# A change to a kernel

A Trainium2 kernel in raw Bass. Each change is traced through the code before it is run; then its result is given, and at the end why.

## The inputs

From the reference program:

~~~python
kernel_name = 'mk_xattn_seq_d4_seqx_r4_5b8101'
~~~

The reference program's inputs, by name, type and shape:

~~~text
x: float32 [32, 128, 256]
ctx_1024: float32 [32, 128, 256]
mask_SxS2_ik0: int32 [128, 128]
mask_Bx1x1xS2_if1: int32 [32, 1, 1, 128]
L0_xattn_Wq1: float32 [16, 256, 16]
L0_xattn_Wk1: float32 [16, 256, 16]
L0_xattn_Wv1: float32 [16, 256, 16]
L0_xattn_Wq2: float32 [16, 256, 16]
L0_xattn_Wk2: float32 [16, 256, 16]
L0_xattn_Wv2: float32 [16, 256, 16]
L0_xattn_ln1_g: float32 [256]
L0_xattn_ln1_b: float32 [256]
L0_xattn_ln2_g: float32 [256]
L0_xattn_ln2_b: float32 [256]
L0_xattn_ln3_g: float32 [256]
L0_xattn_ln3_b: float32 [256]
L0_xattn_fc1_w: float32 [256, 256]
L0_xattn_fc1_b: float32 [256]
L0_xattn_fc2_w: float32 [256, 256]
L0_xattn_fc2_b: float32 [256]
L1_xattn_self_wq: float32 [256, 256]
L1_xattn_self_bq: float32 [256]
L1_xattn_self_wk: float32 [256, 256]
L1_xattn_self_bk: float32 [256]
L1_xattn_self_wv: float32 [256, 256]
L1_xattn_self_bv: float32 [256]
L1_xattn_self_wo: float32 [256, 256]
L1_xattn_self_bo: float32 [256]
L1_xattn_cross_wq: float32 [256, 256]
L1_xattn_cross_bq: float32 [256]
L1_xattn_cross_wk: float32 [256, 256]
L1_xattn_cross_bk: float32 [256]
L1_xattn_cross_wv: float32 [256, 256]
L1_xattn_cross_bv: float32 [256]
L1_xattn_cross_wo: float32 [256, 256]
L1_xattn_cross_bo: float32 [256]
L1_xattn_ff_w1: float32 [256, 1024]
L1_xattn_ff_b1: float32 [1024]
L1_xattn_ff_w2: float32 [1024, 256]
L1_xattn_ff_b2: float32 [256]
L1_xattn_n1_g: float32 [256]
L1_xattn_n1_b: float32 [256]
L1_xattn_n2_g: float32 [256]
L1_xattn_n2_b: float32 [256]
L1_xattn_n3_g: float32 [256]
L1_xattn_n3_b: float32 [256]
L2_xattn_Wq: float32 [256, 1024]
L2_xattn_bq: float32 [1024]
L2_xattn_Wk: float32 [256, 1024]
L2_xattn_bk: float32 [1024]
L2_xattn_Wv: float32 [256, 1024]
L2_xattn_bv: float32 [1024]
L2_xattn_Wo: float32 [1024, 256]
L2_xattn_bo: float32 [256]
L2_xattn_gamma: float32 [256]
L2_xattn_beta: float32 [256]
L3_xattn_W_qkv: float32 [768, 256]
L3_xattn_b_qkv: float32 [768]
L3_xattn_W_o: float32 [256, 256]
L3_xattn_b_o: float32 [256]
L3_xattn_ln_gamma: float32 [256]
L3_xattn_ln_beta: float32 [256]
~~~

## The kernel

This version passes the check below. Parts that the changes do not touch are left out, as marked.

~~~python
from contextlib import ExitStack
import numpy as np
import concourse.bass as bass
from concourse import mybir
ALU = mybir.AluOpType
ACT = mybir.ActivationFunctionType
AX_X = mybir.AxisListType.X
F32 = mybir.dt.float32
F32R = mybir.dt.float32r
BF16 = mybir.dt.bfloat16
I32 = mybir.dt.int32
P = 128
BATCH, SEQ, D, HEADS = 32, 128, 256, 16
KC = D // P
DK, DK2 = 16, 64
FF0, FF1 = 256, 1024
LANES = 8
ROUNDS = BATCH // LANES
ATTS = 6
SLOTS = BATCH * ATTS
HU = HEADS // 2
TILES = 4
BIG = 2.0 ** 100
EPS = 1e-5
WIDE = 4
MASKED_BY_LENGTH = (0, 1)
NO_OUT_WEIGHT = (0, 1)
MASKED_AFTER_EXP = ()
WEIGHTS = [("q0", D), ("k0", D), ("v0", D), ("q1", D), ("k1", D), ("v1", D), ("f0", FF0), ("g0", D),
           ("q2", D), ("k2", D), ("v2", D), ("o2", D), ("q3", D), ("k3", D), ("v3", D), ("o3", D),
           ("f1", FF1), ("g1", D), ("q4", HEADS * DK2), ("k4", HEADS * DK2), ("v4", HEADS * DK2), ("o4", D),
           ("q5", D), ("k5", D), ("v5", D), ("o5", D)]
W_ROWS = {"g1": FF1, "o4": HEADS * DK2}
COLUMN_BIASES = [("f0", FF0), ("q2", D), ("k2", D), ("q3", D), ("k3", D), ("f1", FF1),
                 ("q4", HEADS * DK2), ("k4", HEADS * DK2), ("v4", HEADS * DK2), ("q5", D), ("k5", D)]
ROWS = [("ln0g", D), ("ln0b", D), ("ln1g", D), ("ln1b", D), ("lnfg", D), ("lnfb", D), ("g0", D),
        ("v2", D), ("o2", D), ("ln2g", D), ("ln2b", D), ("v3", D), ("o3", D), ("ln3g", D), ("ln3b", D),
        ("g1", D), ("lnhg", D), ("lnhb", D), ("o4", D), ("ln4g", D), ("ln4b", D),
        ("v5", D), ("o5", D), ("ln5g", D), ("ln5b", D)]
ROWS_EARLY = 7
def offsets(parts, width=lambda n: n):
    at, out = 0, {}
    for name, n in parts:
        out[name] = at
        at += width(n)
    return out, at
W_AT, W_COLS = {}, 0
for _name, _n in WEIGHTS:
    W_AT[_name] = W_COLS
    W_COLS += W_ROWS.get(_name, D) // P * _n
CB_AT, CB_COLS = offsets(COLUMN_BIASES, lambda n: n // P)
ROW_AT, ROW_COLS = offsets(ROWS)
CONSTS = [("ident", P), ("causal", P), ("khead", 4), ("qhead", HU), ("iota", P)]
C_AT, C_COLS = offsets(CONSTS)
LN_OF = {("att", 0): "ln0", ("att", 1): "ln1", ("ff", 1): "lnf", ("att", 2): "ln2", ("att", 3): "ln3",
         ("ff", 3): "lnh", ("att", 4): "ln4", ("att", 5): "ln5"}
XT_FOR_ATT = [0, 1, 3, 4, 6, 7]
XT_FOR_FF = {1: 2, 3: 5}
XT_AFTER = [None, ("att", 0), ("att", 1), ("ff", 1), ("att", 2), ("att", 3), ("ff", 3), ("att", 4)]
ADDED_AFTER_XT = {2: "g0", 3: "o2", 4: "o3", 5: "g1", 6: "o4", 7: "o5"}
def att(n):
    return n // LANES % ATTS
def batch(n):
    return n // (LANES * ATTS) * LANES + n % LANES
def slot(b, a):
    return b // LANES * LANES * ATTS + a * LANES + b % LANES
def wide(n):
    return att(n) == WIDE
NARROW = dict(XT=-1.2, TM=-1.5, SM=-1.25, K=-0.92, Q=-0.86, L=-0.42, V=0.3, CT=0.4, MT=0.86, PV=2.66, E1=3.2,
              E2=3.54, E3=3.74, XF=4.4, F1=4.62, F2=4.9, seen0=-1.15, seen1=3.66, keys=-0.88, q0=-0.78,
              mask_row=-0.3, residual=3.3, LN=3.4, T=1.5, H=0.5, rXT=0.03, rCT=0.03, rK=0.03, rQ=0.03, rL=0.03,
              rV=0.03, rMT=0.03, rPV=0.03, rE1=0.03, rE2=0.03, rE3=0.03, rF1=0.03, rF2=0.03, max=0.12, exp=0.12,
              LNe=0.25, LN3=0.06, LNf=0.05, rXF=0.03)
OWN = {0: dict(XT=-1.456, rXT=-0.187, seen0=-1.418, CT=2.116, rCT=0.016, K=-1.012, rK=-0.393, keys=-0.654, Q=-0.714,
               rQ=-0.106, V=-0.33, rV=0.231, q0=-0.946, L=-0.448, rL=0.15, max=0.108, exp=0.005, MT=1.188, rMT=-0.048,
               PV=2.498, rPV=-0.2, E1=2.71, rE1=0.054, residual=2.874, LN=3.452, LNe=0.548, seen1=4.56),
       1: dict(XT=-1.496, rXT=0.293, TM=-2.964, SM=-2.156, K=-1.388, rK=0.258, keys=-1.056, Q=-0.622, rQ=-0.086,
               V=-0.098, rV=0.06, q0=-0.946, L=-0.404, rL=0.064, max=0.068, exp=0.226, MT=1.15, rMT=0.134, PV=2.428,
               rPV=-0.036, E1=2.926, rE1=-0.03, residual=2.9, LN=3.476, LNe=0.448, XF=3.948, rXF=0.12, F1=4.42,
               rF1=-0.006, F2=4.798, rF2=-0.042, LNf=0.08),
       2: dict(XT=-2.306, rXT=0.12, K=-1.158, rK=0.088, keys=-0.592, Q=-0.682, rQ=0.01, V=-0.288, rV=-0.152, max=-0.02,
               exp=0.084, MT=1.006, rMT=0.026, PV=2.482, rPV=-0.032, E1=2.784, rE1=-0.04, E2=3.368, rE2=0.036, E3=4.26,
               rE3=0.034, LN3=0.054, LNe=0.11),
       3: dict(F2=5.282, XT=-2.294, rXT=0.009, mask_row=-1.232, K=-1.694, rK=0.074, keys=-0.238, Q=-0.936, rQ=0.046,
               V=-0.098, rV=-0.33, max=-0.03, exp=0.086, MT=1.064, rMT=-0.186, PV=2.418, rPV=-0.036, E1=2.676, rE1=0.01,
               E2=3.248, rE2=-0.02, E3=4.086, rE3=0.063, LN3=0.1, LNe=0.096, XF=4.61, rXF=-0.124, F1=4.958, rF1=0.003,
               rF2=0.119, LNf=0.746),
       5: dict(XT=-2.382, rXT=-0.084, K=-1.208, rK=0.156, keys=-0.784, Q=-0.834, rQ=-0.028, V=1.292, rV=0.06, max=0.144,
               exp=-0.035, MT=1.076, rMT=0.01, PV=2.316, rPV=-0.134, E1=2.89, rE1=-0.006, E2=3.074, rE2=-0.022, E3=3.694,
               rE3=0.021, LN3=0.242, LNe=0.528)}
BROAD = dict(XT=-1.398, Q=-0.354, Q1=0.142, K=-0.678, K1=0.284, S=0.028, S1=0.458, V=1.158, V1=0.912, TP=1.068,
             TP1=1.23, PV=1.352, PV1=1.512, E3=2.14, sums=0.676, sums1=1.146, scale=0.57, scale1=1.186,
             rXT=-0.138, rK=0.122, rQ=0.206, rV=0.074, rTP=-0.046, rPV=-0.025, max=0.12, exp=0.267, rE3=0.052,
             LNe=0.618, LN3=0.122, rK1=0.136, rQ1=-0.034, rV1=0.108, rTP1=-0.008, rPV1=0.274, max1=0.24,
             exp1=0.422)
SETUP = {"ln1b": ("BT", "ln1b"), "f0": ("BC", "f0"), "lnfb": ("BT", "lnfb"), "q2": ("BC", "q2"), "k2": ("BC", "k2"),
         "v2": ("BV", "v2"), "wide bias": ("wide bias", "v4"), "o4": ("BV", "o4")}
SETUP_AT = [(9.13, "ln1b"), (9.43, "f0"), (10.13, "lnfb"), (10.43, "q2"), (10.73, "k2"), (11.13, "v2"),
            (11.63, "wide bias"), (11.93, "o4")]
def scaled_by_act(norm):
    return att(norm[1]) == 1
def at_of(a):
    return BROAD if a == WIDE else {**NARROW, **OWN[a]}
def make_orders():
    orders = {"PE": [], "ACT": [], "DVE": [], "POOL": [], "SP": []}
    def put(engine, at, *item):
        orders[engine].append((round(at * 1000), item))
    def tile(at, reader, behind, *item):
        put("PE", at, *item)
        put(reader, at + behind, *item)
    def norm(at, end, what, n):
        put("DVE", at, "LN", what, n)
        put("POOL", at + 0.01, "rstd", what, n)
        if scaled_by_act((what, n)):
            put("ACT", at + end, "LN end", what, n)
        else:
            put("DVE", at + end, "LN end", what, n)
    steps = {}
    for n in range(SLOTS):
        a, b, o = att(n), batch(n), at_of(att(n))
        tile(n + o["XT"], "ACT", o["rXT"], "XT", XT_FOR_ATT[a], b)
        if XT_FOR_ATT[a] in ADDED_AFTER_XT:
            put("POOL", n + o["XT"] + 0.15, "add", XT_FOR_ATT[a], b)
        if a == WIDE:
            for h, t in enumerate(("", "1")):
                u = 2 * n + h
                tile(n + o["Q" + t], "ACT", o["rQ" + t], "Q", n, h)
                tile(n + o["K" + t], "DVE", o["rK" + t], "K", n, h)
                tile(n + o["V" + t], "DVE", o["rV" + t], "V", n, h)
                put("PE", n + o["S" + t], "S", u)
                put("DVE", n + o["S" + t] + o["max" + t], "max", u)
                put("ACT", n + o["S" + t] + o["exp" + t], "exp", u)
                put("DVE", n + o["sums" + t], "sums", u)
                put("POOL", n + o["scale" + t], "scale", u)
                for r in range(2):
                    tile(n + o["TP" + t] + 0.01 * r, "ACT", o["rTP" + t], "TP", u, r)
                tile(n + o["PV" + t], "ACT", o["rPV" + t], "PVW", u)
            tile(n + o["E3"], "DVE", o["rE3"], "E3", n)
            norm(n + o["E3"] + o["LN3"], o["LNe"], "att", n)
            continue
        if a == 0:
            put("DVE", n + o["seen0"], "seen0", b)
            put("POOL", n + o["seen0"] + 0.02, "seen0", b)
            tile(n + o["CT"], "ACT", o["rCT"], "CT", b)
        if a == 1:
            put("POOL", n + o["TM"], "token mask", n)
            tile(n + o["SM"], "DVE", 0.03, "SM", n)
        if a == 3:
# ... lines 149 to 186 left out
    for at, name in SETUP_AT:
# ... lines 188 to 191 left out
    for at, parts in steps.items():
# ... lines 193 to 200 left out
ORDER = make_orders()
ON_TILES = {"BT", "BC", "BV", "XT", "CT", "SM", "K", "Q", "V", "L", "MT", "PV", "PVW", "E1", "E2", "E3", "F1", "F2", "TP"}
def pick(engine, kinds):
    return [it for it in ORDER[engine] if it[0] in kinds]
def scored(step_part):
    out = []
    for it in ORDER["PE"]:
        if it[0] == "ST" and it[step_part] is not None:
            out.append(it[step_part])
        elif it[0] == "S" and step_part == 1:
            out.append(it[1])
    return out
def score_bank_users():
    users = ([], [])
    for it in ORDER["PE"]:
        if it[0] == "ST":
            for part, u in zip(("S", "T"), it[1:]):
                if u is not None:
                    users[u % 2].append((part, u))
        elif it[0] == "S":
            users[it[1] % 2].append(("W", it[1]))
    return {user: (line[i - 1] if i else None) for line in users for i, user in enumerate(line)}
INDEX = {
    "tile": pick("PE", ON_TILES),
# ... lines 225 to 250 left out
AT = {k: {key: i for i, key in enumerate(v)} for k, v in INDEX.items()}
BANK_BEFORE = score_bank_users()
assert INDEX["norm"] == INDEX["rstd"] and INDEX["length"] == INDEX["q0"]
assert INDEX["norm_end"] == [key for key in INDEX["norm"] if not scaled_by_act(key)]
assert INDEX["norm_act"] == [key for key in INDEX["norm"] if scaled_by_act(key)]
assert INDEX["narrow"] == INDEX["keys"] == INDEX["e1"]
def last_on_pe():
    last = {}
    for it in INDEX["tile"]:
        if it[0] in ("Q", "K", "V"):
            a = att(it[1])
            if it[0] == "Q" or a in (0, 2):
                last[(XT_FOR_ATT[a], batch(it[1]))] = it
        elif it[0] == "F1":
            last[(XT_FOR_FF[att(it[1])], batch(it[1]))] = it
    return last
XT_LAST = last_on_pe()
FOLDED = {it[1]: i + 1 for i, it in enumerate(pick("DVE", {"BC"}))}
def place_probabilities(count):
# ... lines 270 to 272 left out
    for it in ORDER["ACT"]:
        if it[0] == "exp":
            n = it[1] // 2
            key, until = ("exp", it[1]), ("TP", it[1], 1) if wide(n) else ("PV", n)
        elif it[0] == "TP" and it[2] == 0:
            key, until = ("turned", it[1]), ("PVW", it[1])
        else:
# ... lines 280 to 284 left out
P_HOME, P_FREED_BY = place_probabilities(4)
def build(nc, x, ctx_in, mask_ss, mask_bs, weights, col_bias, row_vec, consts, out):
    with ExitStack() as stack:
        def sb(name, shape, dt=F32):
            return stack.enter_context(nc.sbuf_tensor(name, shape, dt))
        def ring(count, name, shape, dt=F32):
            return [sb(f"{name}{i}", shape, dt) for i in range(count)]
        def sem(name):
            return stack.enter_context(nc.semaphore(name))
        W = sb("W", [P, W_COLS])
        RV = sb("RV", [P, ROW_COLS])
        CB = sb("CB", [P, CB_COLS])
# ... lines 297 to 304 left out
        X, CT = ring(LANES, "X", [P, D]), ring(LANES, "CT", [P, D])
        seen0, seen1 = ring(LANES, "seen0_", [P, 1]), ring(LANES, "seen1_", [P, 1])
        c_in, CmT = ring(2, "c_in", [P, D]), ring(2, "CmT", [P, D])
        XT = ring(4, "XT", [P, D])
# ... lines 309 to 311 left out
        OT = ring(3, "OT", [P, 4 * P])
        O, OnT, Y, xc = ring(1, "O", [P, D]), ring(1, "OnT", [P, D]), ring(1, "Y", [P, D]), ring(2, "xc", [P, D])
        H = sb("H", [P, FF1])
        Qw, Kw, V64 = sb("Qw", [P, 4 * P]), sb("Kw", [P, 4 * P]), ring(2, "V64_", [P, 4 * P])
        nmax, nmax_w = ring(2, "nmax", [P, P]), ring(2, "nmax_w", [P, HU])
        q0 = ring(2, "q0_", [P, 2, P])
# ... lines 318 to 325 left out
        SC = [stack.enter_context(nc.psum_tensor(f"SC{i}", [P, 1024], F32)) for i in range(2)]
        M = [stack.enter_context(nc.psum_tensor(f"M{i}", [P, 512], F32)) for i in range(TILES)]
# ... lines 328 to 353 left out
        def weight(name, k, a, b):
            n = dict(WEIGHTS)[name]
            return W[:, W_AT[name] + k * n + a:W_AT[name] + k * n + b]
        def row(name, n=D):
            return RV[:, ROW_AT[name]:ROW_AT[name] + n]
        def bias(name, c):
            return CB[:, CB_AT[name] + c:CB_AT[name] + c + 1]
        def done(kind, key):
            return AT[kind][key] + 1
        def waiter(eng):
            passed = {}
            def once(s, value):
                if passed.get(s, 0) < value:
                    eng.wait_ge(s, value)
                    passed[s] = value
            return once
        def tile_of(it):
            return M[AT["tile"][it] % TILES]
        def on_ring(buffers, kind, key):
            return buffers[AT[kind][key] % len(buffers)]
        def lane(b):
            return b % LANES
        def heads(mask):
            return mask.unsqueeze(1).to_broadcast([mask.shape[0], 4, P])
        def whole(i):
            return Pr[3][:, i * 64:(i + 1) * 64].bitcast(BF16)
        def beta_t(name, k):
            at = {"ln1b": 0, "lnfb": D}[name] + k * P
            return Kw[:, at:at + P]
        def chunks(ap):
            return ap.rearrange("p (c t) -> p c t", t=P)
        block = stack.enter_context(nc.Block())
        @block.sync
        def _(sp):
            once = waiter(sp)
            def load_x(b):
                sp.dma_start(X[lane(b)][:, :], x[b, :, :]).then_inc(x_loaded[lane(b)], 16)
            def load_weight(name):
                rows, n = W_ROWS.get(name, D), dict(WEIGHTS)[name]
                dst = W[:, W_AT[name]:W_AT[name] + rows // P * n].rearrange("p (k n) -> p k n", n=n)
                sp.dma_start(dst, weights[name].rearrange("(k p) n -> p k n", p=P)).then_inc(w_in[name], 16)
            def load_context(b):
                sp.dma_start(c_in[b % 2][:, :], ctx_in[b, :, :]).then_inc(c_loaded[b % 2], 16)
# ... lines 397 to 433 left out
        def _(pe):
            once = waiter(pe)
            def evicted(it):
                if it in AT["tile_act"]:
                    once(tile_act, done("tile_act", it))
                else:
                    once(tile_dve, done("tile_dve", it))
            def free_tile(it):
                i = AT["tile"][it]
                if i >= TILES - 1:
                    once(ready_dve, 1)
                if i >= TILES:
                    evicted(INDEX["tile"][i - TILES])
            def free_scores(part, u):
                before = BANK_BEFORE[(part, u)]
                if before is None:
                    return
                if before[0] == "S":
                    pe.wait_ge(maxima, done("max", before[1]))
                else:
                    pe.wait_ge(probs, done("exp", before[1]))
            def product(dst, lhsTs, rhss):
                for k, (a, b) in enumerate(zip(lhsTs, rhss)):
                    last = pe.matmul(dst, a, b, start=(k == 0), stop=(k == len(lhsTs) - 1))
                return last
            def turn(dst, src, n):
                for i in range(n):
                    last = pe.transpose(dst[:, i * P:(i + 1) * P], src[:, i * P:(i + 1) * P], ident[:, :])
                return last
            def by_weight(it, name, src, tiles, first=0):
                once(w_in[name], 16)
                for j in range(tiles):
                    m = (first + j) * P
                    last = product(tile_of(it)[:, j * P:(j + 1) * P],
                                   [weight(name, k, m, m + P) for k in range(KC)],
                                   [src[:, k * P:(k + 1) * P] for k in range(KC)])
                last.then_inc(tile_full, 1)
            def by_tokens(it, name, parts, n, at=0):
                once(w_in[name], 16)
                product(tile_of(it)[:, 0:n], parts,
                        [weight(name, k, at, at + n) for k in range(len(parts))]).then_inc(tile_full, 1)
            def split(src, count):
                return [src[:, k * P:(k + 1) * P] for k in range(count)]
            def mask_table(u):
                return None if u is None else {0: causal_t, 2: mask_ss_t}.get(att(u // 2))
            def blocks(i):
                return ident_b[32 * i:32 * i + 32, 32 * i:32 * i + 32]
            def all_masks(s_u, t_u):
                parts = []
                for u, first in ((s_u, 0), (t_u, 2)):
                    if mask_table(u) is not None:
                        parts += [(mask_table(u), SC[u % 2], e, first + e) for e in range(2)]
                for j in range(4):
                    for table, bank, e, i in parts:
                        pe.matmul(bank[32 * j:32 * j + 32, e * 512:(e + 1) * 512], blocks(i),
                                  heads(table[32 * i:32 * i + 32, j, :]), start=True, stop=False, skip_group_check=True)
            def score_products(u):
                n, h = u // 2, u % 2
                q, k = on_ring(Qx, "narrow", n), on_ring(Kx, "narrow", n)
                lines = []
                for e in (2 * h, 2 * h + 1):
                    line, bank = [], SC[h][:, e % 2 * 512:(e % 2 + 1) * 512]
                    rows, one = slice(32 * e, 32 * e + 32), slice(32 * e, 32 * e + 1)
                    if att(n) == 3:
                        m = mask_row[batch(n) % 3]
                        line.append((bank, ones_b[one, :], heads(m[one, :])))
                    for j in range(4):
                        half_of, c = j // 2, j % 2
                        line.append((bank[:, j * P:(j + 1) * P], q[rows, half_of, c * P:(c + 1) * P],
                                     k[rows, half_of, c * P:(c + 1) * P]))
                    lines.append(line)
                return lines
            def turned_products(u):
                n, h = u // 2, u % 2
                q, k = on_ring(Qx, "narrow", n), on_ring(Kx, "narrow", n)
                lines = []
                for e in (2 * h, 2 * h + 1):
                    rows, bank = slice(32 * e, 32 * e + 32), SC[h][:, e % 2 * 512:(e % 2 + 1) * 512]
                    lines.append([(bank[:, j * P:(j + 1) * P], k[rows, j // 2, j % 2 * P:(j % 2 + 1) * P],
                                   q[rows, j // 2, j % 2 * P:(j % 2 + 1) * P]) for j in range(4)])
                return lines
            def make_tables():
                once(ready_act, 1)
                pe.wait_ge(bias_done, 1)
                pe.transpose(M[TILES - 1][:, 0:BATCH], Pr[2][0:BATCH, P:2 * P],
                             ident[0:BATCH, 0:BATCH]).then_inc(masks_turned, 1)
                pe.wait_ge(mask_whole, 1)
                for which in range(2):
                    mask, bank = whole(which), SC[0][:, which * 512:(which + 1) * 512]
                    for j in range(4):
                        for i in range(4):
                            rows = [ident_b[:, 32 * j:32 * j + 32], mask] if i < 2 else [mask[:, 32 * j:32 * j + 32], ident_b[:, :]]
                            last = pe.matmul(bank[32 * i:32 * i + 32, j * P:(j + 1) * P], rows[0], rows[1], start=True,
                                             stop=True, skip_group_check=True)
                last.then_inc(causal_turned, 1)
            for step, it in enumerate(ORDER["PE"]):
                if step == 3:
                    make_tables()
                kind = it[0]
                if kind in ON_TILES:
                    free_tile(it)
                if kind == "XT":
                    _, j, b = it
                    once(ready_act, 1)
                    key = XT_AFTER[j] and (XT_AFTER[j][0], slot(b, XT_AFTER[j][1]))
                    if key is None:
                        pe.wait_ge(x_loaded[lane(b)], 16 * (b // LANES + 1))
                    elif scaled_by_act(key):
                        pe.wait_ge(normed_act, done("norm_act", key))
                    else:
                        pe.wait_ge(normed, done("norm_end", key))
                    turn(tile_of(it), X[lane(b)], KC).then_inc(tile_full, 1)
                elif kind == "CT":
                    b = it[1]
                    pe.wait_ge(c_loaded[b % 2], 16 * (b // 2 + 1))
                    turn(tile_of(it), c_in[b % 2], KC).then_inc(tile_full, 1)
                elif kind == "BT":
                    once(rows_in, 16)
                    turn(tile_of(it), row(it[1]), KC).then_inc(tile_full, 1)
                elif kind == "BC":
                    name = it[1]
                    once(w_in[name], 16)
                    evicted(("BT", "ln1b" if name == "f0" else "lnfb"))
                    for j in range(KC):
                        last = product(tile_of(it)[:, j:j + 1], [weight(name, k, j * P, (j + 1) * P) for k in range(KC)],
                                       [beta_t("ln1b" if name == "f0" else "lnfb", k)[:, 0:1] for k in range(KC)])
                    last.then_inc(tile_full, 1)
                elif kind == "BV":
                    if it[1] == "v2":
                        evicted(("BT", "lnfb"))
                        by_tokens(it, "v2", [beta_t("lnfb", k) for k in range(KC)], D)
                    else:
                        pe.wait_ge(wide_bias, 1)
                        by_tokens(it, "o4", split(Qw, 4) + split(H, 4), D)
                elif kind == "SM":
                    n = it[1]
                    once(ready_dve, 1)
                    pe.wait_ge(diag_done, done("batch", batch(n)))
                    pe.matmul(tile_of(it)[:, 0:P], ones_b[:, :], seen_diag[batch(n) % 2][:, :], start=True,
                              stop=True).then_inc(tile_full, 1)
                elif kind in ("K", "V"):
                    _, n, c = it
                    a, b = att(n), batch(n)
                    if a in (0, 2):
                        evicted(("XT", XT_FOR_ATT[a], b))
                        src = on_ring(XT, "xt", (XT_FOR_ATT[a], b))
                    elif a == 1:
                        evicted(("SM", n))
                        src = CmT[b % 2]
                    else:
                        evicted(("CT", b))
                        src = CT[lane(b)]
                    if kind == "K":
                        by_weight(it, f"k{a}", src, 4 if a == WIDE else 2, 4 * c)
                    else:
                        by_tokens(it, f"v{a}", split(src, KC), 512 if a == WIDE else D, 512 * c)
                elif kind == "Q":
                    _, n, c = it
                    a, b = att(n), batch(n)
                    evicted(("XT", XT_FOR_ATT[a], b))
                    by_weight(it, f"q{a}", on_ring(XT, "xt", (XT_FOR_ATT[a], b)), 4 if a == WIDE else 2, 4 * c)
                elif kind == "L":
                    n = it[1]
                    pe.wait_ge(q0_done, done("q0", n))
                    evicted(("K", n, 0))
                    k, q = on_ring(K, "narrow", n), on_ring(q0, "q0", n)
                    product(tile_of(it)[:, 0:P], [q[:, c, :] for c in range(KC)],
                            split(k, KC)).then_inc(tile_full, 1)
                elif kind == "ST":
                    _, s_u, t_u = it
                    once(tables_done, 1)
                    s_lines, t_lines, filled = [], [], {}
                    if s_u is not None:
                        free_scores("S", s_u)
                    if t_u is not None:
                        free_scores("T", t_u)
                    all_masks(s_u, t_u)
                    if s_u is not None:
                        n = s_u // 2
                        evicted(("Q", n, 0))
                        once(keys_done, done("keys", n))
                        if att(n) in MASKED_BY_LENGTH:
                            once(len_done, done("length", n))
                        if att(n) == 3:
                            pe.wait_ge(mask_done, done("batch", batch(n)))
                        s_lines = score_products(s_u)
                    if t_u is not None:
                        evicted(("MT", t_u // 2))
                        t_lines = turned_products(t_u)
                    starts = [mask_table(s_u) is None] * len(s_lines) + [mask_table(t_u) is None] * len(t_lines)
                    lines = s_lines + t_lines
                    for i in range(max(len(line) for line in lines)):
                        for at, (line, starting) in enumerate(zip(lines, starts)):
                            if i < len(line):
                                dst, lhsT, rhs = line[i]
                                filled[at] = pe.matmul(dst, lhsT, rhs, start=(starting and i == 0),
                                                       stop=(i == len(line) - 1), skip_group_check=True)
                                if i == len(line) - 1 and at == 1 and s_lines:
                                    filled[at].then_inc(s_scores, 1)
                                if i == len(line) - 1 and at == len(lines) - 1 and t_lines:
                                    filled[at].then_inc(t_scores, 1)
                elif kind == "S":
                    u = it[1]
                    n, h = u // 2, u % 2
                    free_scores("W", u)
                    evicted(("Q", n, h))
                    evicted(("K", n, h))
                    for t in range(4):
                        for r in range(2):
                            rows, cols = slice(64 * r, 64 * r + 64), slice(t * P, (t + 1) * P)
                            last = pe.matmul(SC[h][:, r * 512 + t * P:r * 512 + (t + 1) * P], Qw[rows, cols],
                                             Kw[rows, cols], start=True, stop=True, skip_group_check=True)
                    last.then_inc(s_scores, 1)
                elif kind == "MT":
                    n = it[1]
                    pe.wait_ge(maxima, done("max", 2 * n + 1))
                    turn(tile_of(it), on_ring(nmax, "narrow", n), 1).then_inc(tile_full, 1)
                elif kind == "PV":
                    n = it[1]
                    if att(n) in MASKED_AFTER_EXP:
                        pe.wait_ge(masked, done("masked", 2 * n + 1))
                    else:
                        pe.wait_ge(probs, done("exp", 2 * n + 1))
                    evicted(("V", n, 0))
                    for b in range(4):
                        p = Pr[P_HOME[("exp", 2 * n + b % 2)]]
                        for t in range(4):
                            at = (t // 2 * 4 + (1 - t % 2) * 2 + b // 2) * P
                            last = pe.matmul(tile_of(it)[32 * t:32 * t + 32, b * P:(b + 1) * P],
                                             on_ring(V16, "narrow", n)[:, 4 * b + t, :], p[:, at:at + P], start=True,
                                             stop=True, skip_group_check=True)
                    last.then_inc(tile_full, 1)
                elif kind == "TP":
                    _, u, r = it
                    pe.wait_ge(wide_norm, done("wide", u))
                    turn(tile_of(it), Pr[P_HOME[("exp", u)]][:, r * 512:(r + 1) * 512], 4).then_inc(tile_full, 1)
                elif kind == "PVW":
                    u = it[1]
                    n, h = u // 2, u % 2
                    evicted(("TP", u, 1))
                    evicted(("V", n, h))
                    p = Pr[P_HOME[("turned", u)]]
                    for t in range(4):
                        for r in range(2):
                            i = 2 * t + r
                            last = pe.matmul(tile_of(it)[64 * r:64 * r + 64, t * P:(t + 1) * P],
                                             V64[h][:, i * DK2:(i + 1) * DK2],
                                             p[:, r * 512 + t * P:r * 512 + (t + 1) * P], start=True, stop=True,
                                             skip_group_check=True)
                    last.then_inc(tile_full, 1)
                elif kind == "E1":
                    n = it[1]
                    evicted(("PV", n))
                    turn(tile_of(it), on_ring(OT, "context", ("PV", n)), 4).then_inc(tile_full, 1)
                elif kind == "E2":
                    n = it[1]
                    evicted(("E1", n))
                    turn(tile_of(it), on_ring(O, "e1", n), KC).then_inc(tile_full, 1)
                elif kind == "E3":
                    n = it[1]
                    a = att(n)
                    if a == WIDE:
                        evicted(("PVW", 2 * n + 1))
                        parts = [part for h in range(2)
                                 for part in split(on_ring(OT, "context", ("PVW", 2 * n + h)), 4)]
                    else:
                        evicted(("E2", n))
                        parts = split(on_ring(OnT, "e2", n), KC)
                    by_tokens(it, f"o{a}", parts, D)
                elif kind == "F1":
                    _, n, c = it
                    a, b = att(n), batch(n)
                    evicted(("XT", XT_FOR_FF[a], b))
                    src = on_ring(XT, "xt", (XT_FOR_FF[a], b))
                    if a == 1:
                        by_weight(it, "f0", src, FF0 // P)
                    else:
                        by_weight(it, "f1", src, 4, 4 * c)
                elif kind == "F2":
                    n = it[1]
                    a = att(n)
                    evicted(("F1", n, 0 if a == 1 else 1))
                    by_tokens(it, "g0" if a == 1 else "g1", split(H, (FF0 if a == 1 else FF1) // P), D)
        @block.scalar
        def _(act):
            once = waiter(act)
            act.wait_ge(consts_in, 16)
            at = C_AT["ident"]
            act.activation(ident[:, :], Pr[0][:, at:at + P], ACT.Copy)
            act.activation(ident_b[:, :], Pr[0][:, at:at + P], ACT.Copy)
            at = C_AT["causal"]
            act.activation(whole(1), Pr[0][:, at:at + P], ACT.Copy).then_inc(ready_act, 1)
            def keep_tables():
                act.wait_ge(causal_turned, 1)
                for i, table in enumerate((mask_ss_t, causal_t)):
                    last = act.activation(chunks(table[:, :, :].rearrange("p j n -> p (j n)")),
                                          chunks(SC[0][:, i * 512:(i + 1) * 512]), ACT.Copy)
                last.then_inc(tables_done, 1)
                act.wait_ge(cols_in, 16)
            for step, it in enumerate(ORDER["ACT"]):
                if step == 3:
                    keep_tables()
                kind = it[0]
                if kind in ON_TILES:
                    act.wait_ge(tile_full, done("tile", it))
                if kind == "XT":
                    _, j, b = it
                    i = AT["xt"][(j, b)]
                    if i >= len(XT):
                        act.wait_ge(tile_full, done("tile", XT_LAST[INDEX["xt"][i - len(XT)]]))
                    act.activation(XT[i % len(XT)][:, :], tile_of(it)[:, 0:D], ACT.Copy).then_inc(tile_act, 1)
                elif kind == "CT":
                    b = it[1]
                    if b >= LANES:
                        act.wait_ge(tile_full, done("tile", ("V", slot(b - LANES, 5), 0)))
                    act.activation(CT[lane(b)][:, :], tile_of(it)[:, 0:D], ACT.Copy).then_inc(tile_act, 1)
                elif kind == "LN end":
                    _, what, n = it
                    key = (what, n)
                    act.wait_ge(centred, done("norm", key))
                    act.wait_ge(rstd_done, done("norm", key))
                    act.activation(X[lane(batch(n))][:, :], on_ring(xc, "norm", key)[:, :], ACT.Copy,
                                   scale=on_ring(rstd, "norm", key)[:, 0:1]).then_inc(normed_act, 1)
                elif kind == "K":
                    n = it[1]
                    a, k = att(n), on_ring(K, "narrow", n)
                    i = AT["narrow"][n]
                    if i >= len(K):
                        before = INDEX["narrow"][i - len(K)]
                        act.wait_ge(keys_done, done("keys", before))
                        if att(before) in MASKED_BY_LENGTH:
                            act.wait_ge(tile_full, done("tile", ("L", before)))
                    if a in (0, 1):
                        last = act.activation(k[:, :], tile_of(it)[:, 0:D], ACT.Copy)
                    else:
                        if a == 2:
                            once(bias_folded, FOLDED["k2"])
                        for c in range(KC):
                            last = act.activation(k[:, c * P:(c + 1) * P], tile_of(it)[:, c * P:(c + 1) * P],
                                                  ACT.Identity, bias=bias(f"k{a}", c))
                    last.then_inc(tile_act, 1)
                elif kind == "Q":
                    _, n, h = it
                    a = att(n)
                    once(scales_done, 1)
                    if a == WIDE:
                        i = AT["s_unit"][2 * n + h]
                        before = [u for u in INDEX["s_unit"][max(0, i - 3):i] if wide(u // 2)]
                        if before:
                            act.wait_ge(s_scores, done("s_unit", before[-1]))
                        for t in range(4):
                            last = act.activation(Qw[:, t * P:(t + 1) * P], tile_of(it)[:, t * P:(t + 1) * P],
                                                  ACT.Identity, bias=bias("q4", 4 * h + t), scale=DK2 ** -0.5)
                        last.then_inc(tile_act, 1)
                        continue
                    i, q = AT["narrow"][n], on_ring(Qx, "narrow", n)
                    if a == 2:
                        once(bias_folded, FOLDED["q2"])
                    if i >= len(Qx):
                        act.wait_ge(t_scores, done("t_unit", 2 * INDEX["narrow"][i - len(Qx)] + 1))
                    which = {0: 0, 1: 0, 2: 1, 3: 2, 5: 3}[a]
                    for half_of in range(2):
                        for c in range(KC):
                            last = act.activation(q[:, half_of, c * P:(c + 1) * P], tile_of(it)[:, c * P:(c + 1) * P],
                                                  ACT.Identity, bias=q_bias[:, which, c, half_of:half_of + 1],
                                                  scale=q_scale[:, half_of:half_of + 1])
                    last.then_inc(tile_act, 1)
                elif kind == "V":
                    n = it[1]
                    i, v = AT["narrow"][n], on_ring(V16, "narrow", n)
                    if i >= 3:
                        act.wait_ge(tile_full, done("tile", ("PV", INDEX["narrow"][i - 3])))
                    act.activation(v[:, :, 0:DK], tile_of(it)[:, 0:D].rearrange("p (h d) -> p h d", d=DK),
                                   ACT.Copy).then_inc(tile_act, 1)
                elif kind == "exp":
                    u = it[1]
                    p, freed_by = Pr[P_HOME[("exp", u)]], P_FREED_BY[("exp", u)]
                    if freed_by is not None:
                        act.wait_ge(tile_full, done("tile", freed_by))
                    if wide(u // 2):
# ... lines 814 to 826 left out
                elif kind == "TP":
                    _, u, r = it
                    p, freed_by = Pr[P_HOME[("turned", u)]], P_FREED_BY[("turned", u)]
                    if freed_by is not None:
                        act.wait_ge(tile_full, done("tile", freed_by))
                    act.activation(p[:, r * 512:(r + 1) * 512], tile_of(it)[:, :], ACT.Copy).then_inc(tile_act, 1)
                elif kind in ("PV", "PVW"):
                    i, o = AT["context"][it], on_ring(OT, "context", it)
                    if i >= len(OT):
                        before = INDEX["context"][i - len(OT)]
                        act.wait_ge(tile_full, done("tile", ("E1", before[1]) if before[0] == "PV" else ("E3", before[1] // 2)))
                    act.activation(o[:, :], tile_of(it)[:, :], ACT.Copy).then_inc(tile_act, 1)
                elif kind == "E2":
                    n = it[1]
                    i = AT["e2"][n]
                    if i >= len(OnT):
                        act.wait_ge(tile_full, done("tile", ("E3", INDEX["e2"][i - len(OnT)])))
                    act.activation(on_ring(OnT, "e2", n)[:, :], tile_of(it)[:, 0:D], ACT.Copy).then_inc(tile_act, 1)
                elif kind == "F1":
# ... lines 846 to 859 left out
        def _(dve):
            once = waiter(dve)
            made = iter(range(1, 99))
            def then(instruction):
                n = next(made)
                instruction.then_inc(setup, 1)
                dve.wait_ge(setup, n)
# ... lines 867 to 905 left out
            at = CB_AT["q4"]
            dve.tensor_scalar(CB[:, at:at + 8], CB[:, at:at + 8], DK2 ** -0.5, None, ALU.mult).then_inc(scales_done, 1)
            dve.wait_ge(all_masks_in, 16)
            dve.tensor_scalar(Pr[2][0:BATCH, P:2 * P], Pr[2][0:BATCH, 0:P].bitcast(I32), 0.0, -BIG, ALU.is_equal,
# ... lines 910 to 915 left out
            for it in ORDER["DVE"]:
# ... lines 917 to 919 left out
                if kind == "seen0":
                    b = it[1]
                    dve.wait_ge(x_loaded[lane(b)], 16 * (b // LANES + 1))
                    dve.tensor_reduce(absmax[lane(b)][:, :], X[lane(b)][:, :], AX_X, ALU.max,
                                      apply_absolute_value=True).then_inc(abs0, 1)
                elif kind == "seen1":
                    b = it[1]
                    dve.wait_ge(normed, done("norm_end", ("att", slot(b, 0))))
                    dve.tensor_reduce(absmax[LANES + lane(b)][:, :], X[lane(b)][:, :], AX_X, ALU.max,
                                      apply_absolute_value=True).then_inc(abs1, 1)
                elif kind == "mask row":
                    n = it[1]
# ... lines 932 to 975 left out
                elif kind == "SM":
                    b = batch(it[1])
                    dve.wait_ge(tile_act, done("tile_act", ("CT", b)))
                    if b >= len(CmT):
                        dve.wait_ge(tile_full, done("tile", ("V", slot(b - len(CmT), 1), 0)))
                    dve.tensor_tensor(chunks(CmT[b % 2][:, :]), chunks(CT[lane(b)][:, :]),
                                      tile_of(it)[:, 0:P].unsqueeze(1).to_broadcast([P, KC, P]),
# ... lines 983 to 992 left out
                elif kind == "V":
                    _, n, h = it
                    if att(n) == WIDE:
                        i = AT["wide"][2 * n + h]
                        if i >= 2:
                            dve.wait_ge(tile_full, done("tile", ("PVW", INDEX["wide"][i - 2])))
                        dve.tensor_copy(V64[h][:, :], tile_of(it)[:, :]).then_inc(tile_dve, 1)
                        continue
                    i = AT["narrow"][n]
# ... lines 1002 to 1027 left out
                elif kind == "max":
# ... lines 1029 to 1036 left out
                    else:
# ... lines 1038 to 1042 left out
                        dve.tensor_reduce(nm, SC[h][:, :].rearrange("p (g c t) -> p g c t", c=KC, t=P), AX_X, ALU.max,
                                          negate=True).then_inc(maxima, 1)
                        continue
                    dve.tensor_reduce(nm, SC[h][:, :].rearrange("p (h t) -> p h t", t=P), AX_X, ALU.max,
                                      negate=True).then_inc(maxima, 1)
                elif kind == "sums":
                    u = it[1]
# ... lines 1050 to 1058 left out
                elif kind == "E1":
# ... lines 1060 to 1064 left out
                    dve.wait_ge(recip_done, done("e1", n))
                    if i >= len(O):
                        before = INDEX["e1"][i - len(O)]
                        if att(before) in NO_OUT_WEIGHT:
                            dve.wait_ge(summed, done("residual", before))
# ... lines 1070 to 1101 left out
                elif kind == "LN":
                    _, what, n = it
                    key, a = (what, n), att(n)
                    if what == "att" and a in NO_OUT_WEIGHT:
                        dve.wait_ge(summed, done("residual", n))
                    else:
# ... lines 1108 to 1115 left out
                    dve.wait_ge(var_done, done("norm", key))
                    if i >= 2 and scaled_by_act(INDEX["norm"][i - 2]):
                        once(normed_act, done("norm_act", INDEX["norm"][i - 2]))
                    once(rows_in if ROW_AT[name + "g"] < ROW_AT["v2"] else rows_late_in, 16)
# ... lines 1120 to 1132 left out
        def _(pool):
# ... lines 1134 to 1137 left out
            for it in ORDER["POOL"]:
                kind = it[0]
                if kind == "q0":
# ... lines 1141 to 1145 left out
                    for c in range(KC):
                        dst = on_ring(q0, "q0", n)[:, c, :].rearrange("p (e x s) -> p e x s", x=2, s=DK)
                        last = pool.tensor_tensor(
                            dst[:, :, :, 2 + c], q[:, :, c * P:c * P + 1].rearrange("p x o -> p o x")
                            .to_broadcast([P, 4, 2]), q_rows[:, :, :], ALU.mult)
                    last.then_inc(q0_done, 1)
                elif kind == "keys":
                    n = it[1]
                    pool.wait_ge(tile_act, done("tile_act", ("K", n, 0)))
                    i, k, kx = AT["narrow"][n], on_ring(K, "narrow", n), on_ring(Kx, "narrow", n)
                    if i >= len(Kx):
                        pool.wait_ge(t_scores, done("t_unit", 2 * INDEX["narrow"][i - len(Kx)] + 1))
                    for half_of in range(2):
                        for c in range(KC):
# ... lines 1160 to 1187 left out
                elif kind == "residual":
# ... lines 1189 to 1191 left out
                    i = AT["norm"][key]
                    if i >= len(Y):
                        pool.wait_ge(centred, i - len(Y) + 1)
                    pool.tensor_tensor(on_ring(Y, "norm", key)[:, :], on_ring(O, "e1", n)[:, :], X[lane(b)][:, :],
                                       ALU.add).then_inc(summed, 1)
# ... lines 1197 to 1233 left out
def shape_constants():
    c = np.zeros((P, C_COLS), np.float32)
    p = np.arange(P)[:, None]
    t = np.arange(P)[None, :]
    c[:, C_AT["ident"]:][:, :P] = p == t
    c[:, C_AT["causal"]:][:, :P] = np.where(t > p, -BIG, 0.0)
    c[:, C_AT["khead"]:][:, :4] = p % 64 // DK == np.arange(4)[None, :]
    c[:, C_AT["qhead"]:][:, :HU] = p // DK == np.arange(HU)[None, :]
    c[:, C_AT["iota"]:][:, :P] = t
    return c
def kernel(**inputs):
# ... lines 1245 to 1281 left out
    ap = {k: nc.dram_tensor(k, a.shape, mybir.dt.from_np(a.dtype), kind="ExternalInput").ap() for k, a in arrays.items()}
    out = nc.dram_tensor("out", (BATCH, SEQ, D), F32, kind="ExternalOutput").ap()
# ... lines 1284 to 1288 left out
~~~

## The check

Each version is built for the chip and then run in the instruction-level simulator with its race detector on. The run must end, and the outputs must be finite and agree with the reference within bounds. A version can fail by a data race, a semaphore race, a deadlock, NaN or inf, wrong values, a read of memory that it has not written, or a refusal by the build. The simulator fills memory that was never written with NaN and refuses most reads of bytes that still belong to an earlier tile.

## Change 1, to the kernel above

~~~diff
--- before.py
+++ after.py
@@ -622,12 +622,15 @@
                         t_lines = turned_products(t_u)
                     starts = [mask_table(s_u) is None] * len(s_lines) + [mask_table(t_u) is None] * len(t_lines)
                     lines = s_lines + t_lines
+                    cols = P if mask_table(s_u) is None and mask_table(t_u) is None else 32
                     for i in range(max(len(line) for line in lines)):
                         for at, (line, starting) in enumerate(zip(lines, starts)):
                             if i < len(line):
                                 dst, lhsT, rhs = line[i]
-                                filled[at] = pe.matmul(dst, lhsT, rhs, start=(starting and i == 0),
-                                                       stop=(i == len(line) - 1), skip_group_check=True)
+                                for c in range(0, P, cols):
+                                    filled[at] = pe.matmul(dst[c:c + cols], lhsT[:, c:c + cols], rhs,
+                                                           start=(starting and i == 0), stop=(i == len(line) - 1),
+                                                           skip_group_check=True)
                                 if i == len(line) - 1 and at == 1 and s_lines:
                                     filled[at].then_inc(s_scores, 1)
                                 if i == len(line) - 1 and at == len(lines) - 1 and t_lines:
~~~

### Trace

1. The single hunk sits in the `ST` branch of the PE stream. It adds `cols`, which is 128 when neither `s_u` nor `t_u` has a mask table and 32 otherwise. Each score matmul becomes a loop over `c`, slicing `dst` on partitions and `lhsT` on columns, with `rhs`, `start` and `stop` unchanged. It touches the banks of `SC[0]` and `SC[1]`, reads `Qx`, `Kx`, `ones_b` and `mask_row`, and carries `s_scores` and `t_scores`.

2. Values of `cols`. `mask_table` gives a table for attentions 0 and 2 and `None` for 1, 3, 5 and for a missing unit. With `cols = 128` the loop runs once with `dst[0:128]` and `lhsT[:, 0:128]`, the old instruction. With `cols = 32`, `c` takes 0, 32, 64, 96. A step that pairs a masked unit with an unmasked one splits both, so `start=True` lines are split too.

3. Shapes. For `e = 1`, `j = 2`: `dst` is `bank[:, 256:384]`, `lhsT` is `q[32:64, 1, 0:128]`, shape [32, 128], and `rhs` is [32, 128]. At `c = 64` the piece is `lhsT[:, 64:96]`, [32, 32], into partitions 64 to 95. Output partition m takes column m of `lhsT`, so the four pieces cover partitions 0 to 127 once each with the same products. The Trainium skill, "TensorE: Matmul & The Clock Gate", puts the row tile at the operands' start partition and the column tile at the output's, on 0/32/64/96. Here that is tile (32e, c), a 32 by 32 tile on that grid. For `e = 3`, `c = 96` it is (96, 96), the position `all_masks` uses with `blocks(3)` and `j = 3`.

4. The attention 3 bias line. `ones_b[one, :]` must be 128 wide, since the `SM` matmul fills 128 output partitions from `ones_b[:, :]`. Sliced it is [1, 32], with `rhs` [1, 4, 128] and `dst[c:c + 32]` of 512 columns, one bank per partition. Every byte read was already read by the unsplit matmul, so no new unwritten read arises.

5. Does a repeated `start=True` wipe a sibling piece? The Trainium skill, "PSUM — Partial Sum Buffer", states that a first matmul clears the written-bits of the whole bank, only on the quadrants it writes, and leaves data alone. Unmasked line, `i = 0`: four pieces each clear one quadrant, then write columns 0 to 127. Piece `c = 32` does not touch the bits of quadrant 0. At `i = 1, 2, 3`, `start=False` meets clear bits on columns 128 to 511 and overwrites. For attention 3, `i = 0` sets all 512 columns in each quadrant, and `i = 1..4` add onto the mask row. Both equal the old result.

6. Masked line. `all_masks` writes `bank[32 * j:32 * j + 32, e * 512:(e + 1) * 512]` with `start=True`, setting the bits on all 512 columns per quadrant. The pieces have `start=False` and add scores once per element.

7. Row tiles and banks. The same PSUM page states that different row tiles must not write one bank at once, while column tiles may. For `s_u = 2n`, `t_u` odd: the S lines use rows 0 and 32 into the two banks of `SC[0]`, the T lines rows 64 and 96 into those of `SC[1]`. Each line keeps one row tile and one bank, and the four new neighbours differ only in column tile and quadrant. Does a mask matmul precede a piece from another row tile? For the S unit `blocks(i)` has `i = e` in 0, 1, for T `i` in 2, 3. With `s_u` even and `t_u` odd, mask rows and score rows coincide per bank: (32i, 32j) then (32e, c) with `i = e`. The parity pairing is built in `make_orders`, which is left out. With the opposite parity the rows would differ per bank, an adjacency the unsplit version already has, and the split changes no row tile or bank.

8. Semaphores. `filled[at]` after the loop is the `c = 96` piece. `then_inc(s_scores, 1)` fires at the last `i` with `at == 1`, `t_scores` at the last line, once per unit as before, so `done("s_unit", ...)` and `done("t_unit", ...)` counts stand. Matmuls complete in program order per the TensorE page, so the `c = 96` piece ends after `c = 0, 32, 64` and after line 0's pieces. With only `t_lines`, `at == 1` raises `t_scores` alone because `s_lines` is empty.

9. Waits. `free_scores`, `evicted(("Q", n, 0))`, `once(keys_done, ...)` and `evicted(("MT", ...))` all stand before the loop, and none is removed. Reuse of `Qx` and `Kx` waits on `t_scores`, which still follows their last read. No memory is allocated; only the PE instruction count grows, 16 to 64 per full split step.

10. No fault is found. The riskiest new access is the fourfold `start=True` into one bank on an unmasked line paired with a masked one, closed by `dst[c:c + cols]` confining each clear to its own quadrant. A remaining risk is the unseen pairing of step 7. The version should pass.

Verdict before the run: it passes the check (chance of passing: 85 in 100).

### Result

The version failed with a data race.

~~~text
PsumBankConflict: PSUM bank conflict (core 0): PE WRITE(SC1) and the earlier PE WRITE(SC1) both use PSUM bank 2, partitions 0-31, and nothing orders them: the earlier instruction is PE instruction #98 and engine PE is only synchronized with PE instructions through #47. PSUM collision: two Tensor Engine matmuls from different row tiles (stationary operands at SBUF partitions 0 and 64, tiling mode 32x32) write the same PSUM bank quadrant (partitions 0-31 and 0-31) without ordering. The PE array runs different row tiles of one tiling mode concurrently; on trn2 this is NRT error 1004 (PSUM_COLLISION) at 4 or more fp32 columns per matmul and silently wrong sums at 1-2 columns.
Prior Instruction I-454 :  PE Matmult out=[dt.float32@SC1_set:[[1024, 32], [1, 512]]] in=[dt.bfloat16@causal_t_set:[[512, 32], [0, 4], [1, 128]], dt.bfloat16@ident_b_set:[[128, 32], [1, 32]]] start_tensor_calc=True stop_tensor_calc=False tile_size=(32, 32) tile_position=(0, 0) 
Current Instruction I-462 :  PE Matmult out=[dt.float32@SC1_set:[[1024, 32], [1, 128]]] in=[dt.float32@Kx0_set+32768:[[512, 32], [1, 128]], dt.float32@Qx0_set+32768:[[512, 32], [1, 32]]] start_tensor_calc=False stop_tensor_calc=False tile_size=(32, 32) tile_position=(64, 0) 
~~~

## Trying a fix

The message names two writes to `SC1`, bank 2, partitions 0-31: mask matmul #98, `causal_t` through `ident_b` at tile (0, 0), then the score matmul on `Kx0`/`Qx0` at (64, 0). This is an attention 0 S unit of odd parity: `all_masks` gives every S unit `i` 0 and 1, while `score_products` reads rows 64 and 96. T units of even parity mirror it, with `i` 2 and 3 against rows 0 and 32. Step 7 dismissed this adjacency. The `dst[c:c + cols]` split gives both writes one tiling mode, 32x32, whose row tiles run concurrently. A repair must order crossed masks before scores. Moving `i` alone would pick the wrong orientation, since `make_tables` stores the transposed mask in groups 2 and 3; hence a semaphore wait in `all_masks`.

~~~diff
--- before.py
+++ after.py
@@ -292,4 +292,5 @@
         def sem(name):
             return stack.enter_context(nc.semaphore(name))
+        masks_laid = sem("masks_laid")
         W = sb("W", [P, W_COLS])
         RV = sb("RV", [P, ROW_COLS])
@@ -479,4 +480,5 @@
             def blocks(i):
                 return ident_b[32 * i:32 * i + 32, 32 * i:32 * i + 32]
+            laid = iter(range(1, 2 * SLOTS + 1))
             def all_masks(s_u, t_u):
                 parts = []
@@ -486,6 +488,10 @@
                 for j in range(4):
                     for table, bank, e, i in parts:
-                        pe.matmul(bank[32 * j:32 * j + 32, e * 512:(e + 1) * 512], blocks(i),
-                                  heads(table[32 * i:32 * i + 32, j, :]), start=True, stop=False, skip_group_check=True)
+                        last = pe.matmul(bank[32 * j:32 * j + 32, e * 512:(e + 1) * 512], blocks(i),
+                                         heads(table[32 * i:32 * i + 32, j, :]), start=True, stop=False,
+                                         skip_group_check=True)
+                if any(bank is SC[1 - i // 2] for table, bank, e, i in parts):
+                    last.then_inc(masks_laid, 1)
+                    pe.wait_ge(masks_laid, next(laid))
             def score_products(u):
                 n, h = u // 2, u % 2
~~~

The last mask matmul completes after the earlier ones, so the wait on its increment orders every mask write of a crossed step before the first score piece. In uncrossed steps mask and score share a row tile per bank. Only PE raises and awaits the new semaphore, each time for an instruction already issued, so no deadlock arises. Reuse of a bank is still guarded by `free_scores`. The risks are the total of semaphores and a conflict that this one hid. Chance of passing: 88 in 100.

The patched version passed the check.

The pass confirms that a completion wait between crossed masks and scores clears the message; the patched version was not run on a chip. It cures the fault and keeps the whole split. Given up is some overlap: in a crossed step the other unit's scores wait too. "A repair must order crossed masks before scores" is too strong: matching row tiles with correctly oriented operands, or keeping crossed pieces at 128 columns, also removes the condition.

## Why change 1 failed

The message and the Trainium skill, "PSUM — Partial Sum Buffer", give the rule: unordered TensorE writes from different row tiles of one tiling mode must not share a bank and quadrant. Before the change `lhsT` was [32, 128], so scores and masks were in different modes. How a chip orders two modes is not shown here. The failing version can harm a chip when the two writes overlap in time: error 1004 at 4 or more fp32 columns (not run there).

The trace in hindsight. Step 7 reached the pair and dismissed it: "With the opposite parity the rows would differ per bank, an adjacency the unsplit version already has, and the split changes no row tile or bank."

It assumed that row tile and bank alone decide the collision. Step 3 had already found each piece to be "a 32 by 32 tile", the shape of the mask matmuls. The mode was what the split changed.

The step also treated parity as unseen, but the printed code settles that odd units are scored. `MT` waits on `done("max", 2 * n + 1)`, and `for u, first in ((s_u, 0), (t_u, 2))` ignores parity.

Step 10 inherited the error and ranked the harmless repeated `start=True` as the main risk. Steps 3 and 5 hold. The "16 to 64" in step 9 leaves out the two mask-row matmuls of an attention 3 `s_u`, which would make a split step that holds them and a T unit 18 to 72; the pairing of units is in left-out lines.

To carry over. When a matmul is split so that its tile size changes, list the unordered matmuls that write the same bank and quadrant and now share its tiling mode. Compare their stationary start partitions for every unit index that can select the bank or the rows.
